# GRU recurrence followed by a gated feed-forward layer with quantized weights

A Trainium2 kernel in raw Bass, and a series of changes to it. Each change is traced through the code, then its result is given.

The kernel runs a GRU over T steps and feeds its states, in blocks of TB steps, to a quantized gated feed-forward layer; the shapes here are B = 4, KC = 4 and TB = 32. For each step TensorE opens banks 0 to 3 with identity matmuls that inject the input terms (`start=True`), then accumulates the recurrent products in `products` from the fp16 weight parts `whh_hi` and `whh_lo` and the split state `hs`. VectorE sums the parts in `recurrence`, ScalarE applies sigmoid and tanh, and VectorE writes the new state to `hs` and to the ring `hcur`. GpSimd copies each state to `hist` and splits the next block's input terms into `inj`. Explicit semaphores order all of this: `r_done` to `nb_done` pass sums to VectorE, `r_sum` to `nb_sum` give the banks back, and `ha_hi` to `hb_lo` announce the parts of the new state.

## The inputs

The reference program's inputs, by name, type and shape:

~~~text
x: float32 [4, 512, 512]
cond_2048: float32 [4, 512]
L0_cond_W_ih: float32 [512, 1536]
L0_cond_W_hh: float32 [512, 1536]
L0_cond_b_ih: float32 [1536]
L0_cond_b_hh: float32 [1536]
L0_ffn_w1: float32 [2048, 512]
L0_ffn_g1: float32 [512]
L0_ffn_w2: float32 [2048, 512]
L0_ffn_g2: float32 [512]
L0_ffn_w3: float32 [512, 2048]
L0_ffn_g3: float32 [2048]
~~~

## The kernel

This version passes the check below. Parts that the changes do not touch are left out, as marked.

~~~python
from contextlib import ExitStack
import concourse.bass as bass
from concourse import mybir
F32 = mybir.dt.float32
F16 = mybir.dt.float16
BF16 = mybir.dt.bfloat16
I32 = mybir.dt.int32
ALU = mybir.AluOpType
ACT = mybir.ActivationFunctionType
AX = mybir.AxisListType
RED = bass.bass_isa.ReduceOp
P = 128
ROUND = 12582912.0
EXPONENT = 0x7F800000
def gru_ffn_program(nc, x, h0, w_ih, w_hh, b_ih, b_hh, w1, g1, w2, g2, w3, g3, out):
    B, T, D = x.shape
    H = w1.shape[0]
    KC = D // P
    HC = H // P
    TB = P // B
    NBLK = T // TB
    GB = 3 * KC * B
    OW = 512
    NOC = H // OW
    EPS = 1e-8
    NQ = 4
    QS = TB // NQ
    RING = 4
    CW = 1024
    ctx = ExitStack()
    with ctx:
        def sb(name, shape, dt):
            return ctx.enter_context(nc.sbuf_tensor(name, shape, dt))
        def sem(name):
            return ctx.enter_context(nc.semaphore(name))
        bank = [ctx.enter_context(nc.psum_tensor(f"bank{i}", [P, OW], F32)) for i in range(8)]
        ps_r, ps_z = (bk[:, 0:4 * KC * B].rearrange("p (v s) -> p v s", s=4) for bk in bank[0:2])
        ps_n = [bk[:, 0:6 * 2 * B].rearrange("p (v s) -> p v s", s=6) for bk in bank[2:4]]
        ps_gi = (bank[4], bank[5])
        ps_a, ps_b = bank[6], bank[7]
        ps_a16, ps_b16 = ps_a[:, :].bitcast(BF16), ps_b[:, :].bitcast(BF16)
        whh_hi = sb("whh_hi", [P, KC, 3 * D], F16)
        whh_lo = sb("whh_lo", [P, KC, 3 * D], F16)
        wih = sb("wih", [P, KC, 3 * D], F32)
        hs = sb("hs", [P, KC, B, 3], F16)
        hcur = sb("hcur", [P, RING, KC * B, 3], F32)
        hist = sb("hist", [P, KC, TB, B], F32)
        pre = sb("pre", [P, 2, KC * B], F32)
        rmul = sb("rmul", [P, KC * B, 6], F32)
        zg = sb("zg", [P, KC * B], F32)
        nsum = sb("nsum", [P, KC * B, 6], F32)
        mixf = sb("mixf", [P, KC * B, 3], F32)
        mixa = sb("mixa", [P, KC * B, 3], F32)
        inj = sb("inj", [P, TB, 12 * 4 * B], BF16)
        vst = sb("vst", [P, 12, P], F32)
        vres = sb("vres", [P, 12, P // NQ], F32)
        xT = sb("xT", [P, KC, P], F32)
        xb = sb("xb", [P, D], F32)
        identf = sb("identf", [P, P], F32)
        identb = sb("identb", [P, P], BF16)
        onesf = sb("onesf", [P, P], F32)
        kconst = sb("kconst", [P, 6], F32)
        sc = sb("sc", [P, 16], F32)
        rowm = sb("rowm", [P, KC + 2], F32)
        bias_in = sb("bias_in", [12, 2, P], F32)
        biasT = sb("biasT", [P, 2, 12], F32)
        bias = sb("bias", [P, 12], F32)
        bnv = sb("bnv", [P, 4], F32)
        h0_in = sb("h0_in", [B, D], F32)
        start = sb("start", [P, 16], F32)
        W_SCALE, H_SCALE, C, INV_C, INV_H = (sc[:, i:i + 1] for i in range(5))
        W_MAX, H_MAX = sc[:, 6:7], sc[:, 7:8]
        raw = sb("raw", [P, HC * D], F32)
        g1r = sb("g1r", [P, D], F32)
        g2r = sb("g2r", [P, D], F32)
        g3r = sb("g3r", [P, H], F32)
        w12t = sb("w12t", [P, 2, KC, H], BF16)
        w3t = sb("w3t", [P, HC, D], BF16)
        wq = sb("wq", [P, 2, CW], BF16)
        asum = sb("asum", [P, 3, 8], F32)
        asum1 = sb("asum1", [P, 3], F32)
# ... lines 82 to 109 left out
        abs_act, abs_done, mean_ps, mean_sb, ratio_done, ln_done, wtanh_done, wq_done, wtr_ps, wtr_sb = (
            sem(n) for n in ("abs_act", "abs_done", "mean_ps", "mean_sb", "ratio_done", "ln_done", "wtanh_done",
                             "wq_done", "wtr_ps", "wtr_sb"))
        r_done, z_done, na_done, nb_done, r_sum, z_sum, na_sum, nb_sum, r_gate, z_gate, ca_done, cb_done, mix_ready = (
            sem(n) for n in ("r_done", "z_done", "na_done", "nb_done", "r_sum", "z_sum", "na_sum", "nb_sum", "r_gate",
                             "z_gate", "ca_done", "cb_done", "mix_ready"))
        ha_hi, hb_hi, ha_full, hb_full, ha_lo, hb_lo, hist_done = (
            sem(n) for n in ("ha_hi", "hb_hi", "ha_full", "hb_full", "ha_lo", "hb_lo", "hist_done"))
        n_done, n_sum, c_done = (na_done, nb_done), (na_sum, nb_sum), (ca_done, cb_done)
        h_hi, h_full, h_lo = (ha_hi, hb_hi), (ha_full, hb_full), (ha_lo, hb_lo)
        xT_ps, xT_sb, gi_ps, gi_sb, inj_chain, inj_done = (
# ... lines 121 to 130 left out
        def at_least(eng, semaphore, value):
            if not isinstance(value, int) or value > 0:
                eng.wait_ge(semaphore, value)
        def wcols(w, k, g, c):
            return w[:, k, g * D + c * P:g * D + (c + 1) * P]
        GI_STEPS = {3: 4, 4: 4, 5: 2, 6: 4, 7: 2, 12: 2, **{s: 2 for s in range(13, 28)}}
        UP0, DOWN0 = 13, 8
        UP_STEPS = {UP0 + i: i for i in range(4 * NOC)}
        ABS = (1, 18, 50)
        MEAN = (5, 22, 54)
        TANH = (tuple(range(6, 14)), tuple(range(23, 31)), tuple(range(58, 66)))
        LN = ((31, 0, 2), (56, 2, 3))
        FFN_W = (w1, w2, w3)
        CHUNKS = [(i, c) for i in range(3) for c in range(8)]
        def ps_w16(n):
            return ps_b16 if n < 8 else ps_gi[1][:, :].bitcast(BF16)
        def tanh_chunk(t, lag):
            for n, (i, c) in enumerate(CHUNKS):
                if TANH[i][c] + lag == t:
                    return n, i, c
            return None
        PEELED = 3
        def each_iteration(eng, iteration):
            for b in range(PEELED):
                iteration(b, True, True, b >= 1, b >= 2)
            with eng.Fori(PEELED, NBLK - 1) as b:
                iteration(b, True, True, True, True)
            iteration(NBLK - 1, True, False, True, True)
            iteration(NBLK, False, False, True, True)
            iteration(NBLK + 1, False, False, False, True)
# ... lines 161 to 168 left out
            def load_x(dst, b, done):
                sp.dma_start(dst, x[:, bass.ds(b * TB, TB), :].rearrange("b t d -> t b d")).then_inc(done, 16)
            def load_raw(i):
                sp.dma_start(raw[:, :].rearrange("p (r n) -> p r n", r=FFN_W[i].shape[0] // P),
                             FFN_W[i].rearrange("(r p) n -> p r n", p=P)).then_inc(raw_in, 16)
# ... lines 174 to 208 left out
        def _(pool):
            pool.memset(identf[:, :], 0.0).then_inc(const_done, 1)
            pool.memset(onesf[:, :], 1.0).then_inc(const_done, 1)
            for i, value in enumerate((1.0 / D, 1.0 / H, EPS, -0.5, 0.0, ROUND)):
                last = pool.memset(kconst[:, i:i + 1], value)
            last.then_inc(const_done, 1)
            pool.wait_ge(const_done, 3)
            pool.affine_select(out=identf[:, :], in_=identf[:, :], compare_op=ALU.not_equal, fill=1.0, base=0,
# ... lines 217 to 226 left out
            def split_inputs(g, q):
# ... lines 228 to 230 left out
                for i, (lo, n, step) in enumerate(((0, 8, 3), (8, 4, 6))):
# ... lines 232 to 237 left out
                    at_least(pool, inj_done, 2 * NQ * g + 2 * q + i - 1)
                    pool.tensor_tensor(part[:, :, :, :, 0], v4, z4, ALU.add).then_inc(inj_chain, 1)
                    pool.wait_ge(inj_chain, done + 1)
                    pool.tensor_tensor(r4, v4, part[:, :, :, :, 0], ALU.subtract).then_inc(inj_chain, 1)
                    pool.wait_ge(inj_chain, done + 2)
                    pool.tensor_tensor(part[:, :, :, :, 1], r4, z4, ALU.add).then_inc(inj_chain, 1)
                    pool.wait_ge(inj_chain, done + 3)
                    pool.tensor_tensor(part[:, :, :, :, 2], r4, part[:, :, :, :, 1], ALU.subtract).then_inc(inj_done, 1)
            def keep_state(t, b, s):
                for half in range(2):
                    pool.wait_ge(h_full[half], t + 1)
                if s == 0:
                    at_least(pool, tok_ps, b)
                pool.tensor_tensor(hist[:, :, s, :], hcur[:, s % RING, :, 2].rearrange("p (c b) -> p c b", c=KC), zero2,
                                   ALU.add).then_inc(hist_done, 1)
            def inv_rms(n, width, src, dst, chain, done):
                pool.tensor_tensor(st[:, dst:dst + 1], st[:, src:src + 1], kconst[:, width:width + 1], ALU.mult)\
                    .then_inc(chain, 1)
                pool.wait_ge(chain, 2 * n + 1)
                pool.tensor_tensor(st[:, dst + 1:dst + 2], st[:, dst:dst + 1], kconst[:, 2:3], ALU.add)\
                    .then_inc(chain, 1)
                pool.wait_ge(chain, 2 * n + 2)
                pool.tensor_tensor(st[:, dst + 2:dst + 3], st[:, dst + 1:dst + 2], kconst[:, 3:4], ALU.pow)\
                    .then_inc(done, 1)
# ... lines 262 to 281 left out
                            inv_rms(j, 0, 0, 1, rs_chain, rs_done)
                        for oc in range(NOC):
                            n = NOC * j + oc
                            if s == UP0 + 4 + 4 * oc:
                                pool.wait_ge(sa_done, n + 1)
                                at_least(pool, hh_done, n)
                                pool.tensor_tensor(u[:, :], sg[:, :], sa[:, :], ALU.mult).then_inc(u_done, 1)
                            if s == UP0 + 6 + 4 * oc:
                                pool.wait_ge(hh_done, n + 1)
                                if oc == 0:
                                    at_least(pool, hy_done, NOC * j)
                                    at_least(pool, hmax_done, NOC * j)
                                pool.tensor_tensor(hg[:, oc, :], hh[:, :], g3r[:, oc * OW:(oc + 1) * OW], ALU.mult)\
                                    .then_inc(hg_done, 1)
                    if down and s == 0:
                        pool.wait_ge(ss3_done, d + 1)
                        at_least(pool, hscale_done, d)
                        inv_rms(d, 1, 4, 5, rs3_chain, rs3_done)
            for q in range(NQ):
                split_inputs(0, q)
            pool.wait_ge(g_ld, 48)
            each_iteration(pool, iteration)
        @block.tensor
        def _(pe):
            pe.wait_ge(const_done, 5)
            pe.wait_ge(bias_ld, 32)
            pe.wait_ge(h0_ld, 16)
            for i in range(2):
                pe.transpose(ps_b[:, 12 * i:12 * i + 12], bias_in[:, i, :], identf[0:12, 0:12])
            for c in range(KC):
                last = pe.transpose(ps_b[:, 32 + B * c:32 + B * c + B], h0_in[:, c * P:(c + 1) * P], identf[0:B, 0:B])
            last.then_inc(tr_setup, 1)
            def products(out, g, chunks, ks, lo):
                for i, c in enumerate(chunks):
                    for k in ks:
                        if lo:
                            last = pe.matmul(out[:, B * i:B * i + B, 1], wcols(whh_lo, k, g, c), hs[:, k, :, 2],
                                             start=False, stop=False, skip_group_check=True)
                        else:
                            last = pe.matmul(out[:, B * i:B * i + B, 0:2], wcols(whh_hi, k, g, c), hs[:, k, :, 1:3],
                                             start=False, stop=False, skip_group_check=True)
                return last
            def step_products(t, s):
                ALL, KA, KB = range(KC), (0, 1), (2, 3)
                W = 12 * B
                for read, dst, i in ((r_sum, ps_r[:, 0:4 * B, 0:3], 0), (z_sum, ps_z[:, 0:4 * B, 0:3], 1),
                                     (na_sum, ps_n[0], 2), (nb_sum, ps_n[1], 3)):
                    pe.wait_ge(read, t + 1)
                    pe.matmul(dst, identb[:, :], inj[:, s, W * i:W * i + W], start=True, stop=False,
                              skip_group_check=True)
                pe.wait_ge(ha_hi, t + 1)
                products(ps_r, 0, ALL, KA, True)
                products(ps_z, 1, ALL, KA, True)
                pe.wait_ge(ha_lo, t + 1)
                products(ps_r, 0, ALL, KA, False)
                products(ps_z, 1, ALL, KA, False)
                products(ps_n[0], 2, KA, KA, True)
                products(ps_n[0], 2, KA, KA, False)
                pe.wait_ge(hb_hi, t + 1)
                products(ps_r, 0, ALL, KB, True)
                pe.wait_ge(hb_lo, t + 1)
                products(ps_r, 0, ALL, KB, False).then_inc(r_done, 1)
                products(ps_z, 1, ALL, KB, True)
                products(ps_z, 1, ALL, KB, False).then_inc(z_done, 1)
                products(ps_n[0], 2, KA, KB, True)
                products(ps_n[0], 2, KA, KB, False).then_inc(na_done, 1)
                products(ps_n[1], 2, KB, ALL, True)
                products(ps_n[1], 2, KB, ALL, False).then_inc(nb_done, 1)
            def transpose_x(g):
                pe.wait_ge(x_in, 16 * g + 16)
                at_least(pe, gi_ps, 3 * g)
                at_least(pe, o_done, g - 3)
                at_least(pe, hqT_sb, 2 * (g - 3))
                at_least(pe, sa_done, NOC * (g - 2))
                for c in range(KC):
                    last = pe.transpose(ps_a[:, c * P:(c + 1) * P], xb[:, c * P:(c + 1) * P], identf[:, :])
                last.then_inc(xT_ps, 1)
            def input_products(g, first, count):
                for m in range(first, first + count):
                    q, j, k = m // 16, m % 16 // KC, m % KC
                    if m == 0:
                        pe.wait_ge(xT_sb, g + 1)
                    if m % 16 == 0:
                        at_least(pe, gi_sb, 3 * g + (0, -1, 1)[q])
                        if q == 1 and isinstance(g, int) and 1 <= g <= PEELED:
                            pe.wait_ge(mean_sb, g)
                            at_least(pe, wtr_sb, (0, 16, 24)[g - 1])
                    last = pe.matmul(ps_gi[q % 2][:, j * P:(j + 1) * P],
                                     wih[:, k, q * D + j * P:q * D + (j + 1) * P], xT[:, k, :],
                                     start=(k == 0), stop=(k == KC - 1), skip_group_check=True)
                    if m % 16 == 15:
                        last.then_inc(gi_ps, 1)
            def mean_weights(i):
                pe.wait_ge(abs_done, i + 1)
                pe.wait_ge(gi_sb, (3, 5, 8)[i])
                pe.matmul(ps_gi[1][:, 0:1], onesf[:, :], asum1[:, i:i + 1], start=True, stop=True).then_inc(mean_ps, 1)
            def transpose_weights(n):
                pe.wait_ge(wq_done, n + 1)
                pe.wait_ge(mean_sb, n // 8 + 1)
                at_least(pe, wtr_sb, n)
                if n in (8, 16):
                    pe.wait_ge(gi_sb, 5 if n == 8 else 8)
                for m in range(8):
                    last = pe.transpose(ps_w16(n)[:, m * P:(m + 1) * P], wq[:, n % 2, m * P:(m + 1) * P], identb[:, :])
                last.then_inc(wtr_ps, 1)
            def iteration(b, steps, gi, up, down):
                g, j, d = b + 1, b - 1, b - 2
                early = isinstance(b, int) and b < PEELED
                gi_at = 0
                for s in range(TB):
# ... lines 392 to 406 left out
                    if up:
                        if s == 0:
# ... lines 409 to 412 left out
                            for c in range(KC):
                                last = pe.transpose(ps_b[:, c * P:(c + 1) * P], hist[:, c, :, :], identf[:, :])
                            last.then_inc(tok_ps, 1)
                        if s == UP0 - 1:
                            pe.wait_ge(xq_done, 2 * j + 2)
# ... lines 418 to 421 left out
                            for i in range(2):
                                for c in range(KC):
                                    last = pe.transpose(ps_b16[:, (KC * i + c) * P:(KC * i + c + 1) * P],
                                                        xq[:, i, c * P:(c + 1) * P], identb[:, :])
                            last.then_inc(xqT_ps, 1)
                        if s in UP_STEPS:
                            oc, part = UP_STEPS[s] // 4, UP_STEPS[s] % 4
                            i, ps, done = ((0, ps_a, a_ps), (1, ps_b, b_ps))[part // 2]
                            n = NOC * j + oc
                            if part == 0:
# ... lines 432 to 439 left out
                            for k in (0, 1) if part % 2 == 0 else (2, 3):
                                last = pe.matmul(ps[:, :], xqT[:, KC * i + k, :], w12t[:, i, k, oc * OW:(oc + 1) * OW],
                                                 start=(k == 0), stop=(k == KC - 1), skip_group_check=True)
                            if part % 2:
                                last.then_inc(done, 1)
                    if down:
                        if s in (5, 7):
# ... lines 447 to 455 left out
                            for m in range(8):
                                last = pe.transpose((ps_b16, ps_a16)[i][:, m * P:(m + 1) * P],
                                                    hq[:, (8 * i + m) * P:(8 * i + m + 1) * P], identb[:, :])
                            last.then_inc(hqT_ps, 1)
                        if DOWN0 <= s < DOWN0 + 4:
                            if s == DOWN0:
# ... lines 462 to 464 left out
                            for m in range(4 * (s - DOWN0), 4 * (s - DOWN0) + 4):
                                last = pe.matmul(ps_a[:, :], hqT[:, m, :], w3t[:, m, :], start=(m == 0),
                                                 stop=(m == HC - 1), skip_group_check=True)
                            if s == DOWN0 + 3:
                                last.then_inc(down_ps, 1)
            transpose_x(0)
            pe.wait_ge(wih_in, 16)
# ... lines 472 to 475 left out
        def _(act):
            act.wait_ge(scales_done, 1)
            for k in range(KC):
                act.activation(whh_hi[:, k, :], whh_raw[:, k, :], ACT.Identity, scale=W_SCALE).then_inc(whh_hi_done, 1)
            def gates(t):
                act.wait_ge(r_sum, t + 2)
                act.activation(rmul[:, :, 3], pre[:, 0, :], ACT.Sigmoid, scale=INV_C).then_inc(r_gate, 1)
                act.wait_ge(z_sum, t + 2)
                act.activation(zg[:, :], pre[:, 1, :], ACT.Sigmoid, scale=INV_C).then_inc(z_gate, 1)
                for half in range(2):
                    v = slice(2 * B * half, 2 * B * half + 2 * B)
                    act.wait_ge(n_sum[half], t + 2)
                    act.activation(mixa[:, v, 0], nsum[:, v, 5], ACT.Tanh, scale=INV_C).then_inc(c_done[half], 1)
            def copy_xT(g):
                act.wait_ge(xT_ps, g + 1)
                at_least(act, gi_ps, 3 * g)
                act.copy(xT[:, :, :], ps_a[:, :].rearrange("p (k n) -> p k n", k=KC)).then_inc(xT_sb, 1)
            def take_inputs(g, q, chunks):
                if chunks[0] == 0:
                    act.wait_ge(gi_ps, 3 * g + q + 1)
                    at_least(act, inj_done, 2 * NQ * g)
                for i in chunks:
                    last = act.activation(vst[:, 4 * q + i, :], ps_gi[q % 2][:, i * P:(i + 1) * P], ACT.Identity,
                                          bias=bias[:, 4 * q + i:4 * q + i + 1], scale=C)
                if chunks[-1] == 3:
                    last.then_inc(gi_sb, 1)
            def iteration(b, steps, gi, up, down):
                g, j, d = b + 1, b - 1, b - 2
# ... lines 504 to 580 left out
        def _(dve):
            count = [0]
            def link(ins):
                count[0] += 1
                ins.then_inc(dve_chain, 1)
                dve.wait_ge(dve_chain, count[0])
            link(dve.memset(rowm[:, KC + 1:KC + 2], 1.0))
            dve.wait_ge(h0_ld, 16)
            link(dve.tensor_reduce(sc[0:B, 8:9], h0_in[:, :], AX.X, ALU.max, apply_absolute_value=True))
            dve.tensor_scalar(rowm[0:B, KC + 1:KC + 2], sc[0:B, 8:9], 1.0, None, ALU.max).then_inc(max_done, 1)
            for k in range(KC):
                dve.wait_ge(whh_in[k], 16)
                ins = dve.tensor_reduce(rowm[:, k:k + 1], whh_raw[:, k, :], AX.X, ALU.max, apply_absolute_value=True)
            link(ins)
            dve.tensor_reduce(rowm[:, KC:KC + 1], rowm[:, 0:KC], AX.X, ALU.max).then_inc(max_done, 1)
            dve.wait_ge(const_done, 7)
            link(dve.tensor_scalar(sc[:, 9:10], W_MAX, 1e-20, None, ALU.max))
            link(dve.tensor_copy(sc[:, 10:11], H_MAX))
            exps = sc[:, 9:11].bitcast(I32)
            link(dve.tensor_scalar(exps, exps, EXPONENT, None, ALU.bitwise_and))
            link(dve.tensor_scalar(sc[:, 0:2].bitcast(I32), exps, -1.0, float((254 + 12) << 23), ALU.mult, ALU.add))
            dve.tensor_tensor(C, W_SCALE, H_SCALE, ALU.mult).then_inc(scales_done, 1)
            dve.wait_ge(scales_done, 1)
            link(dve.tensor_scalar(INV_C.bitcast(I32), C.bitcast(I32), -1.0, float(254 << 23), ALU.mult, ALU.add))
            dve.tensor_scalar(INV_H.bitcast(I32), H_SCALE.bitcast(I32), -1.0, float(254 << 23), ALU.mult, ALU.add)\
                .then_inc(scales_done, 1)
            dve.wait_ge(tr_setup, 1)
            link(dve.tensor_copy(biasT[:, :, :], ps_b[:, 0:24].rearrange("p (a n) -> p a n", a=2)))
            link(dve.tensor_copy(bias[:, 8:12], biasT[:, 0, 8:12]))
            link(dve.tensor_tensor(bias[:, 0:8], biasT[:, 0, 0:8], biasT[:, 1, 0:8], ALU.add))
            dve.tensor_scalar(bias[:, :], bias[:, :], C, None, ALU.mult).then_inc(scales_done, 1)
            link(dve.tensor_scalar(bnv[:, :], biasT[:, 1, 8:12], C, None, ALU.mult))
            injn = inj[:, :, 24 * B:48 * B].rearrange("p t (c b s) -> p t c b s", b=B, s=6)
            for i in range(3):
                link(dve.tensor_copy(injn[:, :, :, :, i],
                                     bnv[:, :].unsqueeze(1).unsqueeze(3).broadcast_to([P, TB, KC, B])))
                if i < 2:
                    link(dve.tensor_tensor(bnv[:, :], bnv[:, :], injn[:, 0, :, 0, i], ALU.subtract))
            link(dve.memset(rmul[:, :, :], 1.0))
            link(dve.memset(rmul[:, :, 0], 0.0))
            link(dve.memset(mixf[:, :, 0], 0.0))
            link(dve.memset(mixa[:, :, 1], 0.0))
            link(dve.tensor_scalar(mixf[:, :, 1], rmul[:, :, 1], H_SCALE, None, ALU.mult))
            h_first = hcur[:, RING - 1, :, 2].rearrange("p (c b) -> p c b", c=KC)
            link(dve.tensor_scalar(h_first, ps_b[:, 32:32 + KC * B].rearrange("p (c b) -> p c b", c=KC), H_SCALE, None,
                                   ALU.mult))
            link(dve.tensor_copy(hs[:, :, :, 2], h_first))
            link(dve.tensor_tensor(hs[:, :, :, 1], h_first, hs[:, :, :, 2], ALU.subtract))
            for i, free in enumerate((r_sum, z_sum, na_sum, nb_sum, ha_hi, hb_hi, ha_lo, hb_lo)):
                dve.memset(start[:, i:i + 1], 0.0).then_inc(free, 1)
            for k in range(KC):
                dve.wait_ge(whh_hi_done, k + 1)
                ins = dve.scalar_tensor_tensor(out=whh_lo[:, k, :], in0=whh_raw[:, k, :], scalar=W_SCALE,
                                               in1=whh_hi[:, k, :], op0=ALU.mult, op1=ALU.subtract)
            ins.then_inc(split_done, 1)
            dve.wait_ge(split_done, 1)
            def recurrence(t, s):
                for i, (done, ps, summed) in enumerate(((r_done, ps_r, r_sum), (z_done, ps_z, z_sum))):
                    dve.wait_ge(done, t + 1)
                    dve.tensor_reduce(pre[:, i, :], ps[:, :, 0:3], AX.X, ALU.add).then_inc(summed, 1)
                dve.wait_ge(r_gate, t + 1)
                for half in range(2):
                    v = slice(2 * B * half, 2 * B * half + 2 * B)
                    dve.wait_ge(n_done[half], t + 1)
                    dve.tensor_tensor_scan(nsum[:, v, :].rearrange("p v s -> p (v s)"),
                                           rmul[:, v, :].rearrange("p v s -> p (v s)"),
                                           ps_n[half].rearrange("p v s -> p (v s)"), 0.0, ALU.mult, ALU.add)\
                        .then_inc(n_sum[half], 1)
                dve.wait_ge(z_gate, t + 1)
                dve.tensor_scalar(mixf[:, :, 2], zg[:, :], -1.0, 1.0, ALU.mult, ALU.add).then_inc(mix_ready, 1)
                dve.tensor_tensor(mixa[:, :, 2], zg[:, :], hcur[:, (s - 1) % RING, :, 2], ALU.mult)\
                    .then_inc(mix_ready, 1)
                dve.wait_ge(mix_ready, 2 * t + 2)
                dve.wait_ge(hist_done, t + 1)
                for half in range(2):
                    v = slice(2 * B * half, 2 * B * half + 2 * B)
                    c = slice(2 * half, 2 * half + 2)
                    f = mixf[:, v, :].rearrange("p v s -> p (v s)")
                    a = mixa[:, v, :].rearrange("p v s -> p (v s)")
                    dve.wait_ge(c_done[half], t + 1)
                    dve.tensor_tensor_scan(hs[:, c, :, :].rearrange("p c b s -> p (c b s)"), f, a, 0.0, ALU.mult,
                                           ALU.add).then_inc(h_hi[half], 1)
                    dve.tensor_tensor_scan(hcur[:, s % RING, v, :].rearrange("p v s -> p (v s)"), f, a, 0.0, ALU.mult,
                                           ALU.add).then_inc(h_full[half], 1)
                for half in range(2):
                    v = slice(2 * B * half, 2 * B * half + 2 * B)
                    c = slice(2 * half, 2 * half + 2)
                    dve.wait_ge(h_hi[half], t + 2)
                    dve.wait_ge(h_full[half], t + 1)
                    dve.tensor_tensor(hs[:, c, :, 1], hcur[:, s % RING, v, 2].rearrange("p (c b) -> p c b", c=2),
                                      hs[:, c, :, 2], ALU.subtract).then_inc(h_lo[half], 1)
            def weights_piece(t):
                for i in range(3):
                    if ABS[i] <= t < ABS[i] + 4:
                        m = t - ABS[i]
                        dve.wait_ge(raw_in, 16 * i + 16)
                        ins = dve.tensor_reduce(asum[:, i, m:m + 1], raw[:, m * CW:(m + 1) * CW], AX.X, ALU.add,
                                                apply_absolute_value=True)
                        if m == 3:
                            link(ins)
                            dve.wait_ge(abs_act, 4 * i + 4)
                            dve.tensor_reduce(asum1[:, i:i + 1], asum[:, i, :], AX.X, ALU.add).then_inc(abs_done, 1)
                    if MEAN[i] == t:
                        dve.wait_ge(mean_ps, i + 1)
                        c = slice(i, i + 1)
                        link(dve.tensor_scalar(at[:, 0, c], ps_gi[1][:, 0:1], 1.0 / (H * D), None, ALU.mult))
                        link(dve.tensor_scalar(at[:, 2, c], at[:, 0, c], EPS, None, ALU.add))
                        dve.reciprocal(at[:, 1, c], at[:, 2, c]).then_inc(mean_sb, 1)
                        link(dve.tensor_scalar(at[:, 6, c], at[:, 0, c], -1.0, 1.0, ALU.mult, ALU.add))
                        link(dve.reciprocal(at[:, 7, c], at[:, 6, c]))
                        link(dve.tensor_scalar(at[:, 8, c], at[:, 0, c], 1.0, None, ALU.add))
                        dve.tensor_tensor(at[:, 3, c], at[:, 8, c], at[:, 7, c], ALU.mult).then_inc(ratio_done, 1)
                for at_step, lo, hi in LN:
                    if t == at_step + 1:
                        c = slice(lo, hi)
                        dve.wait_ge(ln_done, 2 * (hi - 1))
                        link(dve.tensor_tensor(at[:, 9, c], at[:, 5, c], at[:, 5, c], ALU.mult))
                        link(dve.tensor_scalar(at[:, 9, c], at[:, 9, c], -1.0, 1.0, ALU.mult, ALU.add))
                        link(dve.reciprocal(at[:, 9, c], at[:, 9, c]))
                        link(dve.tensor_tensor(at[:, 10, c], at[:, 0, c], at[:, 5, c], ALU.subtract))
                        link(dve.tensor_tensor(at[:, 10, c], at[:, 10, c], at[:, 9, c], ALU.mult))
                        link(dve.scalar_tensor_tensor(out=at[:, 11, c], in0=at[:, 4, c], scalar=0.5,
                                                      in1=at[:, 10, c], op0=ALU.mult, op1=ALU.add))
                if tanh_chunk(t, 1):
                    n, i, c = tanh_chunk(t, 1)
                    dve.wait_ge(wtanh_done, n + 1)
                    at_least(dve, wtr_ps, n - 1)
                    dve.tensor_scalar(wq[:, n % 2, :], raw[:, c * CW:(c + 1) * CW], ROUND, -ROUND, ALU.add, ALU.add)\
                        .then_inc(wq_done, 1)
                if tanh_chunk(t, 2):
# ... lines 711 to 720 left out
            def iteration(b, steps, gi, up, down):
                g, j, d = b + 1, b - 1, b - 2
                early = isinstance(b, int) and b < PEELED
                for s in range(TB):
# ... lines 725 to 728 left out
                    if down:
                        if s == 0:
                            dve.wait_ge(hg_done, NOC * d + NOC)
                            dve.tensor_reduce(hmax[:, NOC - 1:NOC], hg[:, NOC - 1, :], AX.X, ALU.max,
                                              apply_absolute_value=True).then_inc(hmax_done, 1)
                            dve.wait_ge(hsq_done, NOC * d + NOC)
                            at_least(dve, rs3_done, d)
                            dve.tensor_reduce(st[:, 4:5], ssq[:, :], AX.X, ALU.add).then_inc(ss3_done, 1)
                        if s == 1:
                            n = 4 * d
                            dve.wait_ge(rs3_done, d + 1)
                            dve.wait_ge(hmax_done, NOC * d + NOC)
                            at_least(dve, hy_done, NOC * d)
                            dve.tensor_reduce(st[:, 8:9], hmax[:, :], AX.X, ALU.max).then_inc(q3_chain, 1)
                            dve.wait_ge(q3_chain, n + 1)
                            dve.tensor_scalar(st[:, 9:10], st[:, 8:9], st[:, 7:8], 1e-4, ALU.mult, ALU.max)\
# ... lines 745 to 754 left out
                        if 3 <= s < 3 + NOC:
                            i = s - 3
                            dve.wait_ge(hy_done, NOC * d + i + 1)
                            at_least(dve, hqT_ps, 2 * d)
                            dve.tensor_scalar(hq[:, i * OW:(i + 1) * OW], hy[:, i % 2, :], -ROUND, 127.0, ALU.add,
                                              ALU.min).then_inc(hq_done, 1)
                        if s in (5, 7):
# ... lines 762 to 766 left out
                        if s == DOWN0 + 4:
# ... lines 768 to 770 left out
                            dve.scalar_tensor_tensor(out=ot, in0=ps_a[:, :], scalar=st[:, 12:13], in1=xres,
                                                     op0=ALU.mult, op1=ALU.add).then_inc(o_done, 1)
                    if up:
                        if s in (8, 9):
                            i = s - 8
                            dve.wait_ge(xg_done, 2 * j + i + 1)
                            dve.tensor_reduce(st[:, 20 + i:21 + i], xg[:, i, :], AX.X, ALU.max,
                                              apply_absolute_value=True).then_inc(xmax_done, 1)
                        if s == 9:
# ... lines 780 to 820 left out
_INS = ['x', 'cond_2048', 'L0_cond_W_ih', 'L0_cond_W_hh', 'L0_cond_b_ih', 'L0_cond_b_hh', 'L0_ffn_w1', 'L0_ffn_g1',
        'L0_ffn_w2', 'L0_ffn_g2', 'L0_ffn_w3', 'L0_ffn_g3']
def kernel(**inputs):
# ... lines 824 to 829 left out
    for name in _INS:
        a = _np.ascontiguousarray(inputs[name])
        arrays[f"in_{name}_dram"] = a
        args.append(nc.dram_tensor(f"in_{name}_dram", a.shape, _mybir.dt.from_np(a.dtype), kind="ExternalInput").ap())
    shape = arrays["in_x_dram"].shape
    args.append(nc.dram_tensor("out_0_dram", shape, _mybir.dt.float32, kind="ExternalOutput").ap())
# ... lines 836 to 839 left out
~~~

## The check

Each version is built for the chip and then run in the instruction-level simulator with its race detector on. The run must end, and the outputs must be finite and agree with the reference within bounds. A version can fail by a data race (a PSUM bank conflict among them), a semaphore race, a deadlock, NaN or inf, wrong values, a read of memory that it has not written, or a refusal by the build. The simulator fills memory that was never written with NaN and refuses most reads of bytes that still belong to an earlier tile.

## Change 1, to the kernel above

This one passes the check and is taken as given; a later change starts from it.

~~~diff
--- before.py
+++ after.py
@@ -42,7 +42,8 @@
         whh_hi = sb("whh_hi", [P, KC, 3 * D], F16)
         whh_lo = sb("whh_lo", [P, KC, 3 * D], F16)
         wih = sb("wih", [P, KC, 3 * D], F32)
-        hs = sb("hs", [P, KC, B, 3], F16)
+        hsr = sb("hsr", [P, 2, KC, B, 3], F16)
+        hs = hsr[:, 0]
         hcur = sb("hcur", [P, RING, KC * B, 3], F32)
         hist = sb("hist", [P, KC, TB, B], F32)
         pre = sb("pre", [P, 2, KC * B], F32)
@@ -644,7 +645,7 @@
                     dve.wait_ge(n_done[half], t + 1)
                     dve.tensor_tensor_scan(nsum[:, v, :].rearrange("p v s -> p (v s)"),
                                            rmul[:, v, :].rearrange("p v s -> p (v s)"),
-                                           ps_n[half].rearrange("p v s -> p (v s)"), 0.0, ALU.mult, ALU.add)\
+                                           ps_n[half][:, 0:2*B].rearrange("p v s -> p (v s)"), 0.0, ALU.mult, ALU.add)\
                         .then_inc(n_sum[half], 1)
                 dve.wait_ge(z_gate, t + 1)
                 dve.tensor_scalar(mixf[:, :, 2], zg[:, :], -1.0, 1.0, ALU.mult, ALU.add).then_inc(mix_ready, 1)
~~~

## Change 2, on top of change 1

~~~diff
--- before.py
+++ after.py
@@ -26,6 +26,7 @@
     NQ = 4
     QS = TB // NQ
     RING = 4
+    VW = 4*2
     CW = 1024
     ctx = ExitStack()
     with ctx:
@@ -34,8 +35,8 @@
         def sem(name):
             return ctx.enter_context(nc.semaphore(name))
         bank = [ctx.enter_context(nc.psum_tensor(f"bank{i}", [P, OW], F32)) for i in range(8)]
-        ps_r, ps_z = (bk[:, 0:4 * KC * B].rearrange("p (v s) -> p v s", s=4) for bk in bank[0:2])
-        ps_n = [bk[:, 0:6 * 2 * B].rearrange("p (v s) -> p v s", s=6) for bk in bank[2:4]]
+        ps_r, ps_z = (bk[:, :].rearrange("p (v s) -> p v s", s=4) for bk in bank[0:2])
+        ps_n = [bk[:, 0:6 * 85].rearrange("p (v s) -> p v s", s=6) for bk in bank[2:4]]
         ps_gi = (bank[4], bank[5])
         ps_a, ps_b = bank[6], bank[7]
         ps_a16, ps_b16 = ps_a[:, :].bitcast(BF16), ps_b[:, :].bitcast(BF16)
@@ -316,17 +317,17 @@
                 for i, c in enumerate(chunks):
                     for k in ks:
                         if lo:
-                            last = pe.matmul(out[:, B * i:B * i + B, 1], wcols(whh_lo, k, g, c), hs[:, k, :, 2],
+                            last = pe.matmul(out[:, B * i:B * i + VW, 1], wcols(whh_lo, k, g, c), hsr[:, :, k, :, 2],
                                              start=False, stop=False, skip_group_check=True)
                         else:
-                            last = pe.matmul(out[:, B * i:B * i + B, 0:2], wcols(whh_hi, k, g, c), hs[:, k, :, 1:3],
+                            last = pe.matmul(out[:, B * i:B * i + VW, 0:2], wcols(whh_hi, k, g, c), hsr[:, :, k, :, 1:3],
                                              start=False, stop=False, skip_group_check=True)
                 return last
             def step_products(t, s):
                 ALL, KA, KB = range(KC), (0, 1), (2, 3)
                 W = 12 * B
                 for read, dst, i in ((r_sum, ps_r[:, 0:4 * B, 0:3], 0), (z_sum, ps_z[:, 0:4 * B, 0:3], 1),
-                                     (na_sum, ps_n[0], 2), (nb_sum, ps_n[1], 3)):
+                                     (na_sum, ps_n[0][:, 0:2*B], 2), (nb_sum, ps_n[1][:, 0:2*B], 3)):
                     pe.wait_ge(read, t + 1)
                     pe.matmul(dst, identb[:, :], inj[:, s, W * i:W * i + W], start=True, stop=False,
                               skip_group_check=True)
@@ -625,6 +626,9 @@
             h_first = hcur[:, RING - 1, :, 2].rearrange("p (c b) -> p c b", c=KC)
             link(dve.tensor_scalar(h_first, ps_b[:, 32:32 + KC * B].rearrange("p (c b) -> p c b", c=KC), H_SCALE, None,
                                    ALU.mult))
+            for bk in bank[0:4]:
+                dve.memset(bk[:, :], 0.0)
+            link(dve.memset(hsr[:, :, :, :, :], 0.0))
             link(dve.tensor_copy(hs[:, :, :, 2], h_first))
             link(dve.tensor_tensor(hs[:, :, :, 1], h_first, hs[:, :, :, 2], ALU.subtract))
             for i, free in enumerate((r_sum, z_sum, na_sum, nb_sum, ha_hi, hb_hi, ha_lo, hb_lo)):
@@ -638,7 +642,7 @@
             def recurrence(t, s):
                 for i, (done, ps, summed) in enumerate(((r_done, ps_r, r_sum), (z_done, ps_z, z_sum))):
                     dve.wait_ge(done, t + 1)
-                    dve.tensor_reduce(pre[:, i, :], ps[:, :, 0:3], AX.X, ALU.add).then_inc(summed, 1)
+                    dve.tensor_reduce(pre[:, i, :], ps[:, 0:4*B, 0:3], AX.X, ALU.add).then_inc(summed, 1)
                 dve.wait_ge(r_gate, t + 1)
                 for half in range(2):
                     v = slice(2 * B * half, 2 * B * half + 2 * B)
~~~

This change widens each matmul in `products` to `VW` rows of `out` fed from both slots of `hsr`, enlarges the `ps_r`, `ps_z` and `ps_n` views, and zeroes those banks and `hsr` during setup. Two things are to be checked: whether the extra columns of each product leave the neighbouring chunks' sums unchanged, and whether the memsets of `bank[0:4]` and `hsr` are ordered before the accesses by `pe` that follow.

`hsr[:, :, k, :, 2]` streams 2 * B = 8 columns, equal to `VW`: slot 0 goes to rows `B * i` to `B * i + 3` of `out`, slot 1 to the next four. Slot 1 is written only by `dve.memset(hsr[:, :, :, :, :], 0.0)`. The identity matmul has set rows 0 to 15 of `ps_r` and `ps_z` (columns 0 to 2) and rows 0 to 7 of `ps_n`, so inside them the extra columns add zero to the next chunk. By the Trainium skill's page "PSUM — Partial Sum Buffer", rows past them, whose bits `start=True` cleared, are overwritten. `0:4*B` and `0:2*B` keep those rows out of every read.

The bank memsets are followed on VectorE by the `hsr` memset, `tensor_copy` and `tensor_tensor`, each passed through `link`, which waits on `dve_chain`. The Trainium skill's page "VectorE: DVE Perf Modes" reports, for a read on the same engine, that a semaphore or one intervening VectorE op removes the stale read; the last bank memset has three ops and three waits behind it. Only then do the `start` memsets raise `r_sum` through `hb_lo` to 1, the counts `pe` waits for at t = 0.

Verdict: it passes the check.

Result: the version passed the check.

## Change 3, on top of change 2

~~~diff
--- before.py
+++ after.py
@@ -317,10 +317,10 @@
                 for i, c in enumerate(chunks):
                     for k in ks:
                         if lo:
-                            last = pe.matmul(out[:, B * i:B * i + VW, 1], wcols(whh_lo, k, g, c), hsr[:, :, k, :, 2],
+                            last = pe.matmul(out[:, B * i:B * i + B, 1], wcols(whh_lo, k, g, c), hs[:, k, :, 2],
                                              start=False, stop=False, skip_group_check=True)
                         else:
-                            last = pe.matmul(out[:, B * i:B * i + VW, 0:2], wcols(whh_hi, k, g, c), hsr[:, :, k, :, 1:3],
+                            last = pe.matmul(out[:, B * i:B * i + B, 0:2], wcols(whh_hi, k, g, c), hs[:, k, :, 1:3],
                                              start=False, stop=False, skip_group_check=True)
                 return last
             def step_products(t, s):
~~~

This change returns the matmuls in `products` to `B` rows of `out` fed from `hs`, keeping the enlarged PSUM views, the `hsr` buffer and the setup memsets. Two things are to be checked: whether the `B`-row products cover every accumulator that `recurrence` reads from `ps_r`, `ps_z` and `ps_n`, and whether the memsets of `bank[0:4]` complete before the first identity matmul writes each bank.

`products` on `ps_r` and `ps_z` takes `ALL`, so i runs 0 to 3 and `B * i:B * i + B` names rows 0 to 15; the reduce reads `0:4*B`, the same 16 rows. On `ps_n` each half has two chunks, rows 0 to 7, and the scan reads `0:2*B`. Every row receives all four k, once from `whh_lo` and once from `whh_hi`, before `r_done`, `z_done`, `na_done` or `nb_done`. Columns these products do not touch, 2 of `ps_r` and 2 to 5 of `ps_n`, come from the identity matmul's 12 * B = 48 columns. Rows 16 to 127 of `ps_r` and `ps_z` and rows 8 to 84 of `ps_n` are never read.

The first identity matmul on each bank waits for count 1 of `r_sum`, `z_sum`, `na_sum` or `nb_sum`, raised by the `start` memsets. Between the bank memsets and those stand three VectorE instructions on `hsr` and `hs`, each followed by a `dve_chain` wait inside `link`. The Trainium skill's page "VectorE: DVE Perf Modes" reports, for a read on the same engine, that one intervening op after a write is enough; here three stand in between, each waited for. Each bank is therefore zeroed before `pe` opens it.

Verdict: it passes the check.

Result: the version passed the check.

## Change 4, on top of change 2

~~~diff
--- before.py
+++ after.py
@@ -626,9 +626,6 @@
             h_first = hcur[:, RING - 1, :, 2].rearrange("p (c b) -> p c b", c=KC)
             link(dve.tensor_scalar(h_first, ps_b[:, 32:32 + KC * B].rearrange("p (c b) -> p c b", c=KC), H_SCALE, None,
                                    ALU.mult))
-            for bk in bank[0:4]:
-                dve.memset(bk[:, :], 0.0)
-            link(dve.memset(hsr[:, :, :, :, :], 0.0))
             link(dve.tensor_copy(hs[:, :, :, 2], h_first))
             link(dve.tensor_tensor(hs[:, :, :, 1], h_first, hs[:, :, :, 2], ALU.subtract))
             for i, free in enumerate((r_sum, z_sum, na_sum, nb_sum, ha_hi, hb_hi, ha_lo, hb_lo)):
~~~

This change removes the setup memsets of `bank[0:4]` and of `hsr`, keeping the `VW`-row matmuls that read both slots of `hsr`. Two things are to be checked: whether every element of `hsr` that `products` streams has been written before its first matmul, and whether the PSUM columns that `products` writes beyond those the identity matmuls set need no prior contents.

`hsr` has two slots of 48 elements, and `hs = hsr[:, 0]` is slot 0. Setup writes `hs[:, :, :, 2]` and `hs[:, :, :, 1]`; `recurrence` writes `hs[:, c, :, :]` and `hs[:, c, :, 1]`. All four stay in slot 0, so with the memset gone no line writes slot 1. At t = 0 the `start` memsets have raised `ha_hi` to 1, and `pe` passes `pe.wait_ge(ha_hi, t + 1)`. The first matmul of `products(ps_r, 0, ALL, KA, True)` streams `hsr[:, :, k, :, 2]` with k = 0: elements 2, 5, 8 and 11, which are written, then 50, 53, 56 and 59 of slot 1, which never were. On a chip the sums could be wrong too, since leftover bytes times `whh_lo` would be added into rows 4 to 7 of `ps_r`, the sums of chunk 1.

The PSUM columns need no prior contents. Each identity matmul has `start=True`, which clears its bank's written bits, so the first product to reach rows 16 to 19 of `ps_r` overwrites them, and `ps[:, 0:4*B, 0:3]` excludes them. The unwritten slot of `hsr` decides.

Verdict: it reads memory that it has not written, or goes out of bounds.

Result: the version read memory that it had not written, or went out of bounds.

~~~text
RuntimeError: Attempt to read data for sbuf tensor hsr (id: 9) accessed memory that's partially uninitialized
~~~
